# Pacing the GpSimd indirect scatter of token rows into the expert slot table

A Trainium2 kernel in raw Bass, reviewed for correctness before it was run.

## The reference

~~~python
import numpy as np
import jax
import jax.numpy as jnp
def _softmax(x, axis=-1):
    return jax.nn.softmax(x, axis=axis)
def _gelu(x):
    return jax.nn.gelu(x, approximate=True)
def _silu(x):
    return jax.nn.silu(x)
def _sigmoid(x):
    return jax.nn.sigmoid(x)
def _layernorm(x, axis=-1, eps=1e-05):
    m = jnp.mean(x, axis=axis, keepdims=True)
    v = jnp.var(x, axis=axis, keepdims=True)
    return (x - m) / jnp.sqrt(v + eps)
def _scatter_add(tgt, idx, src, axis=0):
    return tgt.at[idx].add(src)
def _segment_sum(src, seg, n):
    return jax.ops.segment_sum(src, seg, n)
kernel_name = 'mk_prb_d1_jaxref_r8_b42707'
def setup_inputs(seed: int=0):
    np.random.seed(seed)
    _w = jnp.asarray
    def _L0_attn_setup():
        import jax, jax.numpy as jnp
        import numpy as np
        B, T, D, R = (4, 256, 128, 32)
        key = jax.random.key(seed)
        kx, ku = jax.random.split(key)
        x = jax.random.normal(kx, (B, T, D), dtype=jnp.float32)
        U = jax.random.normal(ku, (D, R), dtype=jnp.float32) * 0.05
        return {'x': x, 'U': U}
    _L0_attn_in = _L0_attn_setup()
    def _L0_ffn_setup():
        import jax, jax.numpy as jnp
        import numpy as np
        B, S, H = (4, 256, 128)
        E, K = (8, 2)
        I_R, I_S = (4 * H, 8 * H)
        CAP_FACTOR = 1.25
        SCALE = 1.0
        key = jax.random.key(seed)
        ks = jax.random.split(key, 9)
        std = 0.02
        return {'x': jax.random.normal(ks[0], (B, S, H), jnp.float32), 'router_w': std * jax.random.normal(ks[1], (E, H), jnp.float32), 'rg': std * jax.random.normal(ks[2], (E, H, I_R), jnp.float32), 'ru': std * jax.random.normal(ks[3], (E, H, I_R), jnp.float32), 'rd': std * jax.random.normal(ks[4], (E, I_R, H), jnp.float32), 'sg': std * jax.random.normal(ks[5], (H, I_S), jnp.float32), 'su': std * jax.random.normal(ks[6], (H, I_S), jnp.float32), 'sd': std * jax.random.normal(ks[7], (I_S, H), jnp.float32)}
    _L0_ffn_in = _L0_ffn_setup()
    _d = {'L0_attn_x': _L0_attn_in['x'], 'L0_attn_U': _L0_attn_in['U'], 'L0_ffn_router_w': _L0_ffn_in['router_w'], 'L0_ffn_rg': _L0_ffn_in['rg'], 'L0_ffn_ru': _L0_ffn_in['ru'], 'L0_ffn_rd': _L0_ffn_in['rd'], 'L0_ffn_sg': _L0_ffn_in['sg'], 'L0_ffn_su': _L0_ffn_in['su'], 'L0_ffn_sd': _L0_ffn_in['sd']}
    _x0 = _d['L0_attn_x']
    _d['L0_attn_x'] = jax.random.normal(jax.random.fold_in(jax.random.key(seed), 1), (4, 512, 128), dtype=_x0.dtype)
    del _x0
    return _d
def reference(L0_attn_x, L0_attn_U, L0_ffn_router_w, L0_ffn_rg, L0_ffn_ru, L0_ffn_rd, L0_ffn_sg, L0_ffn_su, L0_ffn_sd):
    def _L0_attn_ref(x, U):
        import jax, jax.numpy as jnp
        import numpy as np
        B, T, D, R = (4, 256, 128, 32)
        y = jnp.einsum('btd,dr->btr', x, U)
        n = jnp.sum(y * y, axis=-1)
        cross = jnp.einsum('btr,bjr->btj', y, y)
        dist_sq = n[:, :, None] + n[:, None, :] - 2.0 * cross
        attn = jax.nn.softmax(-dist_sq, axis=-1)
        return jnp.einsum('btj,bjd->btd', attn, x)
    def _L0_ffn_ref(x, router_w, rg, ru, rd, sg, su, sd):
        import jax, jax.numpy as jnp
        import numpy as np
        B, S, H = (4, 256, 128)
        E, K = (8, 2)
        I_R, I_S = (4 * H, 8 * H)
        CAP_FACTOR = 1.25
        SCALE = 1.0
        b, s, h = x.shape
        T = b * s
        capacity = max(int(CAP_FACTOR * T / E), 1)
        xf = x.reshape(T, h)
        eps = jnp.finfo(x.dtype).eps
        xn = xf * jax.lax.rsqrt(jnp.mean(xf * xf, axis=-1, keepdims=True) + eps)
        logits = xn @ router_w.T
        probs = jax.nn.softmax(logits, axis=-1)
        topk_p, topk_i = jax.lax.top_k(probs, K)
        rw = topk_p / jnp.sum(topk_p, axis=-1, keepdims=True)
        one_hot = jax.nn.one_hot(topk_i, E, dtype=x.dtype)
        mask = one_hot.sum(1)
        wdense = (one_hot * rw[..., None]).sum(1)
        sel = mask.T.astype(bool)
        order = jnp.argsort(~sel, axis=1, stable=True)
        dispatch = order[:, :capacity]
        count = sel.sum(axis=1)
        valid = (jnp.arange(capacity)[None, :] < count[:, None]).astype(x.dtype)
        xg = xf[dispatch]
        gate = jax.nn.silu(jnp.einsum('ech,ehi->eci', xg, rg))
        up = jnp.einsum('ech,ehi->eci', xg, ru)
        eout = jnp.einsum('eci,eih->ech', gate * up, rd)
        w = jnp.take_along_axis(wdense.T, dispatch, axis=1)
        contrib = eout * (w * valid)[..., None]
        routed = jnp.zeros_like(xf).at[dispatch.reshape(-1)].add(contrib.reshape(-1, h))
        shared = jax.nn.silu(x @ sg) * (x @ su) @ sd
        return shared + SCALE * routed.reshape(b, s, h)
    x = L0_attn_x
    xn = _layernorm(x, axis=-1)
    x = x + _L0_attn_ref(xn, L0_attn_U) + _L0_ffn_ref(xn, L0_ffn_router_w, L0_ffn_rg, L0_ffn_ru, L0_ffn_rd, L0_ffn_sg, L0_ffn_su, L0_ffn_sd)
    return x
_drawn_inputs = setup_inputs
def setup_inputs(seed=0):
    import zlib
    import numpy as np
    out = dict(_drawn_inputs(seed))
    spreads = {}
    factors = {'L0_attn_U': 8.0,
     'L0_ffn_router_w': 8.0,
     'L0_ffn_rg': 8.0,
     'L0_ffn_ru': 8.0,
     'L0_ffn_rd': 8.0,
     'L0_ffn_sg': 6.802,
     'L0_ffn_su': 6.762,
     'L0_ffn_sd': 6.765}
    for name, (base, spread) in spreads.items():
        noise = np.random.default_rng([zlib.crc32(name.encode()), seed]).standard_normal(out[name].shape)
        drawn = base * np.exp(spread * noise) if base else spread * noise
        out[name] = jnp.asarray(drawn.astype(out[name].dtype))
    for name, factor in factors.items():
        out[name] = (out[name] * factor).astype(out[name].dtype)
    return out
~~~

## The kernel before

This version passed the check below.

Parts that the change does not touch are left out, as marked.

~~~python
from contextlib import ExitStack
import concourse.bass as bass
from concourse import mybir
ALU = mybir.AluOpType
ACT = mybir.ActivationFunctionType
AX_X = mybir.AxisListType.X
F32 = mybir.dt.float32
F32R = mybir.dt.float32r
BF16 = mybir.dt.bfloat16
I32 = mybir.dt.int32
P = 128
LN_EPS = 1e-5
RMS_EPS = 1.1920928955078125e-07
CAP_FACTOR = 1.25
TOP_K = 2
def moe_attention_kernel(nc, x_in, U_in, rw_in, rg_in, ru_in, rd_in, sg_in, su_in, sd_in, out):
    B, S, D = x_in.shape
    R = U_in.shape[1]
    E, _, IR = rg_in.shape
    IS = sg_in.shape[1]
    assert D == P and S == 512 and R == 32 and TOP_K == 2
    T = B * S
    NT = T // P
    TG = S // P
    CAP = max(int(CAP_FACTOR * T / E), 1)
    CR = IR // P
    CS = IS // P
    NO_SLOT = E * CAP
    TAIL = CAP - 2 * P
    assert 0 < TAIL <= P and E <= 8
    PASSES = [(0,), (1, 2, 3)]
    pass_of = [i for i, gs in enumerate(PASSES) for _ in gs]
    assert len(pass_of) == B
    WARMING = 60
    EARLY = B - 1
    RW = D + 2
    XB = 5
    ON_DVE = [TG // 2] + [TG - 1] * (B - 1)
    ON_POOL = [1] + [0] * (B - 1)
    WIDE = range(1, EARLY)
    NR = slice(3 * R, 3 * R + 8)
    SPREAD = ()
    ORDER = [("block", b, c) for b in range(EARLY) for c in range(CS)]
# ... lines 44 to 49 left out
    FIRST = at["block", WIDE[0], 0]
    SPLIT = [q for q, (kind, i, _) in enumerate(ORDER) if kind == "expert" or i in WIDE]
    nth_split = {q: w for w, q in enumerate(SPLIT)}
    PARTS = 4
    LAG = 3
    JOBS = [("block", b) for b in WIDE] + [("expert", e) for e in range(E)]
    END = at["expert", E - 1, CR - 1]
    CLOSE = END + 2
# ... lines 58 to 71 left out
    DVE_WEIGHTS = 5
    DVE_DOWN_WEIGHTS = 4
    EW = 5
    RD = 4
    slots_dram = nc.dram_tensor("slots_dram", (E * CAP, RW), F32).ap()
    routed_dram = nc.dram_tensor("routed_dram", (2 * T, D), F32).ap()
# ... lines 78 to 80 left out
    with ExitStack() as ctx:
        def sb(name, shape, dt=F32):
            return ctx.enter_context(nc.sbuf_tensor(name, shape, dt))
        def sem(name):
            return ctx.enter_context(nc.semaphore(name))
# ... lines 86 to 184 left out
        with ExitStack() as room:
            probs = room.enter_context(nc.sbuf_tensor("probs", [P, 2, TG, S], F32))
            ysq = room.enter_context(nc.sbuf_tensor("ysq", [2 * R, B // 2, S], F32))
            norm_parts = room.enter_context(nc.sbuf_tensor("norm_parts", [P, B // 2, S], F32R))
            lgT = room.enter_context(nc.sbuf_tensor("lgT", [P, S], F32))
        with ExitStack() as room:
            ew_more = room.enter_context(nc.sbuf_tensor("ew_more", [P, 2, 2, 2, IR], F32R))
            rd_more = room.enter_context(nc.sbuf_tensor("rd_more", [P, 2, 2, CR, D], F32R))
        with ExitStack() as room:
            routed = room.enter_context(nc.sbuf_tensor("routed", [P, 2, NT, D], F32))
        bank = [ctx.enter_context(nc.psum_tensor(f"bank{i}", [P, 512], F32)) for i in range(8)]
# ... lines 196 to 224 left out
        slots_emptied = sem("slots_emptied")
        scattered = sem("scattered")
        eo_written = [sem(f"eo_written{i}") for i in range(2)]
        routed_loaded = [[sem(f"routed_loaded{k}{g}") for g in range(B)] for k in range(2)]
# ... lines 229 to 234 left out
        ones_set = sem("ones_set")
        wgt_ready = sem("wgt_ready")
        dve_const = sem("dve_const")
        dve_step = sem("dve_step")
        ve_ready = sem("ve_ready")
        root_ready = sem("root_ready")
        rstd_ready, nmr_ready = sem("rstd_ready"), sem("nmr_ready")
        xn_ready = sem("xn_ready")
        xn_ready_act, xn_ready_pool = sem("xn_ready_act"), sem("xn_ready_pool")
        rwT_zeroed = sem("rwT_zeroed")
        rwT_turned, rwT_hi_s, rwT_ready = sem("rwT_turned"), sem("rwT_hi_s"), sem("rwT_ready")
        U_hi_s, U_ready = sem("U_hi_s"), sem("U_ready")
        xnT_turned, xnT_hi_s, xnT_ready = sem("xnT_turned"), sem("xnT_hi_s"), sem("xnT_ready")
        lgT_done, lgT_copied, lg_done = sem("lgT_done"), sem("lgT_copied"), sem("lg_done")
        y_done, y_hi_s, y_ready = sem("y_done"), sem("y_hi_s"), sem("y_ready")
        ysq_ready, n_done, nhi_ready = sem("ysq_ready"), sem("n_done"), sem("nhi_ready")
        norm_split, yL_ready = sem("norm_split"), sem("yL_ready")
        y_lo_s, first_yR = sem("y_lo_s"), sem("first_yR")
        e2_asked, e2_ready = sem("e2_asked"), sem("e2_ready")
        sel_ready, rank_done = sem("sel_ready"), sem("rank_done")
        pos_ready = sem("pos_ready")
        slots_ready = sem("slots_ready")
        places_ready = sem("places_ready")
        score_done, prob_ready = sem("score_done"), sem("prob_ready")
        att_done, att_added = sem("att_done"), sem("att_added")
        sw_hi_s, sw_ready, sw_ready_dve = sem("sw_hi_s"), sem("sw_ready"), sem("sw_ready_dve")
        ew_hi_s, ew_split_dve, ew_split_pool = sem("ew_hi_s"), sem("ew_split_dve"), sem("ew_split_pool")
        rd_hi_s, rd_split_dve, rd_split_pool = sem("rd_hi_s"), sem("rd_split_dve"), sem("rd_split_pool")
        xg_turned, xg_hi_s, xg_ready = sem("xg_turned"), sem("xg_hi_s"), sem("xg_ready")
        gate_done, chunk_done = sem("gate_done"), sem("chunk_done")
        silu_ready, hid_ready = sem("silu_ready"), sem("hid_ready")
        first_down, end_down, turned = sem("first_down"), sem("end_down"), sem("turned")
        sd_hi_s, sd_split = sem("sd_hi_s"), sem("sd_split")
        hid_hi_s, hid_split, parts_used = sem("hid_hi_s"), sem("hid_split"), sem("parts_used")
        out_copied = sem("out_copied")
        block_added, eo_ready = sem("block_added"), sem("eo_ready")
        summed = sem("summed")
        def wait_expert_weights(engine, e):
            if e < DVE_WEIGHTS:
                engine.wait_ge(ew_split_dve, 2 * (e + 1))
            else:
                engine.wait_ge(ew_split_pool, e - DVE_WEIGHTS + 1)
        def wait_expert_down_weights(engine, e):
            if e < DVE_DOWN_WEIGHTS:
                engine.wait_ge(rd_split_dve, e + 1)
            else:
                engine.wait_ge(rd_split_pool, e - DVE_DOWN_WEIGHTS + 1)
        block = ctx.enter_context(nc.Block())
        @block.sync
        def _(sp):
            def load_expert_weights(e, s):
                sp.dma_start(ew_raw[:, s, 0, :], rg_in[e]).then_inc(ew_loaded[s], 16)
                sp.dma_start(ew_raw[:, s, 1, :], ru_in[e]).then_inc(ew_loaded[s], 16)
            def load_down(e, s):
                sp.dma_start(rd_raw[:, s, :, :], rd_in[e].rearrange("(c p) d -> p c d", p=P)
                             ).then_inc(rd_loaded[s], 16)
            def load_slots(e):
                s = e % XB
                rows = slots_dram[e * CAP:(e + 1) * CAP, :]
                sp.dma_start(xg[:, e % XB, 0:2, :], rows[0:2 * P, :].rearrange("(p r) d -> p r d", r=2)
                             ).then_inc(xg_loaded[s], 16)
                sp.dma_start(xg[0:TAIL, e % XB, 2, :], rows[2 * P:CAP, :]).then_inc(xg_loaded[s], 16)
            def load_x(g):
                sp.dma_start(acc[:, TG * g:TG * g + TG, :], x_v[g]).then_inc(x_in_s[g], 16)
            def load_shared(h, first, last):
                cols = slice(2 * P * first, 2 * P * last)
                sp.dma_start(sw_raw[:, 0, cols], sg_in[:, cols]).then_inc(sw_loaded[h], 16)
                sp.dma_start(sw_raw[:, 1, cols], su_in[:, cols]).then_inc(sw_loaded[h], 16)
            for i, loaded in ((0, x_in_s[0]), (2, x_second_half)):
                sp.dma_start(acc[:, i:i + 2, :], x_v[0][:, i:i + 2, :]).then_inc(loaded, 16)
            load_x(1)
            load_shared(0, 0, 1)
            for g in range(2, B):
                load_x(g)
            load_shared(1, 1, 2)
            sp.dma_start(rw_raw[:, :], rw_in).then_inc(rw_loaded, 16)
            sp.dma_start(U_raw[:, :], U_in).then_inc(U_loaded, 16)
            load_shared(2, 2, 4)
            sp.wait_ge(fill_set, 1)
            sp.wait_ge(fill_zeroed, 1)
            sp.dma_start(slots_dram.rearrange("(p a) d -> p a d", p=P),
                         fill[:, :].rearrange("p (o d) -> p o d", o=1).to_broadcast([P, E * CAP // P, RW])
                         ).then_inc(slots_emptied, 16)
            sp.dma_start(sd[:, :, :], sd_in.rearrange("(c p) d -> p c d", p=P)).then_inc(sd_loaded, 16)
            sp.wait_ge(xn_ready, B)
            sp.wait_ge(xn_ready_act, B)
            sp.dma_start(row2[:, :, 2:RW], xn).then_inc(row2_copied, 16)
            sp.wait_ge(sw_ready, CS // 2 - 1)
            sp.wait_ge(sw_ready_dve, 1)
            for e in range(2):
                load_expert_weights(e, e)
                load_down(e, e)
            sp.dma_start(routed_dram.rearrange("(p a) d -> p a d", p=P),
                         fill[:, 2:RW].rearrange("p (o d) -> p o d", o=1).to_broadcast([P, 2 * T // P, D])
                         ).then_inc(routed_zeroed, 16)
            def next_expert_weights(e):
                wait_expert_weights(sp, e - 2)
                load_expert_weights(e, e % 2)
            def next_down(e):
                wait_expert_down_weights(sp, e - 2)
                load_down(e, e % 2)
            def next_slots(e):
                before = e - XB
                sp.wait_ge(eo_written[before % 2], 48 * (before // 2 + 1))
                load_slots(e)
            def load_routed(k):
                for g in range(B):
                    sp.dma_start(routed[:, k, TG * g:TG * g + TG, :].rearrange("p t d -> p (t d)"), routed_v[k, g]
                                 ).then_inc(routed_loaded[k][g], 16)
            for e in range(2, 5):
                next_expert_weights(e)
                next_down(e)
            sp.wait_ge(scattered, 16 * 2 * NT)
            sp.wait_ge(xg_padded, 1)
            load_slots(0)
            load_slots(1)
            next_expert_weights(5)
            next_down(5)
            for e in range(2, XB):
                load_slots(e)
            next_expert_weights(6)
            next_expert_weights(7)
            next_slots(5)
            next_down(6)
            next_slots(6)
            next_down(7)
            next_slots(7)
            for i in range(2):
                sp.wait_ge(eo_written[i], 48 * ((E - i) // 2))
            load_routed(0)
            sp.wait_ge(eo_written[1], 48 * (E // 2))
            load_routed(1)
            for g in range(B - 1):
                sp.wait_ge(summed, B + g + 1)
                sp.dma_start(out_v[g], acc[:, TG * g:TG * g + TG, :]).then_inc(out_written, 16)
            for h in range(2):
                sp.wait_ge(block_added, B + h)
                sp.dma_start(out_v[B - 1][:, 2 * h:2 * h + 2, :],
                             acc[:, TG * (B - 1) + 2 * h:TG * (B - 1) + 2 * h + 2, :]).then_inc(out_written, 16)
            sp.wait_ge(out_written, 16 * (B + 1))
        @block.gpsimd
        def _(pool):
            steps = [0]
            def after(ins):
                steps[0] += 1
                ins.then_inc(pool_step, 1)
                pool.wait_ge(pool_step, steps[0])
            G = nc.gpsimd
            G.iota(fill[:, 1:2].bitcast(I32), pattern=[[0, 1]], base=2 * T, channel_multiplier=0
                   ).then_inc(fill_set, 1)
            G.iota(place_i[:, :], pattern=[[1, NT]], base=0, channel_multiplier=NT)
            G.iota(slot0_i[:, :, :], pattern=[[CAP, E], [0, NT]], base=0, channel_multiplier=0)
            G.iota(e_ids_i[:, :], pattern=[[1, E]], base=0, channel_multiplier=0).then_inc(ids_set, 1)
            G.memset(minus_ones[:, :], -1.0)
            after(G.memset(ones_f[:, :], 1.0))
            G.affine_select(out=ident[:, :], in_=ones_f[:, :], compare_op=ALU.is_equal,
                            fill=0.0, base=0, pattern=[[-1, P]], channel_multiplier=1).then_inc(ident_set, 1)
            G.affine_select(out=tri[:, :], in_=minus_ones[:, :], compare_op=ALU.is_ge,
                            fill=0.0, base=0, pattern=[[-1, P]], channel_multiplier=1)
            pool.wait_ge(ident_set, 1)
            rows = ident[:, NR].rearrange("p (i k) -> p i k", k=2)
            G.tensor_tensor(row_pairs[:, :], rows[:, :, 0], rows[:, :, 1], ALU.add)
            los = ident[:, NR].rearrange("p (i k) -> p i k", k=4)
            after(G.tensor_tensor(lo_rows[:, :], los[:, :, 1], los[:, :, 2], ALU.add))
            after(G.tensor_tensor(minus_lo[:, :], lo_rows[:, 0:1], lo_rows[:, 1:2], ALU.add))
            G.tensor_scalar(minus_lo[:, :], minus_lo[:, :], -1.0, None, ALU.mult)
            G.affine_select(out=seg[:, :].rearrange("p (e t) -> p e t", e=E),
                            in_=ones_f[:, 0:E * NT].rearrange("p (e t) -> p e t", e=E),
                            compare_op=ALU.is_gt, fill=0.0, base=0,
                            pattern=[[0, E], [1, NT]], channel_multiplier=0).then_inc(consts, 1)
            pool.wait_ge(consts, 1)
            G.memset(xg[TAIL:P, :, 2, :], 0.0).then_inc(xg_padded, 1)
            pool.wait_ge(xg_padded, 1)
            def split_shared(i):
                cols = slice(2 * P * i, 2 * P * (i + 1))
                pool.wait_ge(sw_hi_s, i + 1)
                G.tensor_tensor(sw_lo[:, :, cols], sw_raw[:, :, cols], sw_hi[:, :, cols].bitcast(F32),
                                ALU.subtract).then_inc(sw_ready, 1)
            pool.wait_ge(rstd_ready, 1)
            t = ON_DVE[0]
            G.tensor_scalar(xn[:, t, :], acc[:, t, :], mv[:, t, 0:1], rstd[:, 0, t:t + 1],
                            ALU.subtract, ALU.mult).then_inc(xn_ready_pool, 1)
            split_shared(0)
            split_shared(1)
            pool.wait_ge(xnT_turned, 2)
            pool.wait_ge(U_hi_s, 1)
            for j in range(3):
                last = G.tensor_tensor(U_lo[:, j, :], U_raw[:, :], U_hi[:, j, :].bitcast(F32), ALU.subtract)
            last.then_inc(U_ready, 1)
            pool.wait_ge(xnT_turned, B)
            split_shared(3)
            pool.wait_ge(slots_emptied, 16)
            pool.wait_ge(xn_ready, B)
            pool.wait_ge(xn_ready_act, B)
            pool.wait_ge(row2_copied, 16)
            pool.wait_ge(wgt_ready, 1)
            pool.wait_ge(places_ready, 1)
            pool.wait_ge(slots_ready, 1)
            for t in range(NT):
                for k, row in enumerate((row1, row2)):
                    G.indirect_dma_start(
                        slots_dram, bass.IndirectOffsetOnAxis(slot_i[:, k, t:t + 1], 0), row[:, t, 0:RW], None,
                        bounds_check=E * CAP - 1, oob_is_err=False).then_inc(scattered, 16)
            def split_weights(e):
                pool.wait_ge(ew_hi_s, 2 * (e + 1))
                hi, lo = weights_of(e)
                G.tensor_tensor(lo, ew_raw[:, e % 2, :, :], hi.bitcast(F32), ALU.subtract).then_inc(ew_split_pool, 1)
            def split_down_weights(e):
                pool.wait_ge(rd_hi_s, e + 1)
                hi, lo = down_weights_of(e)
                G.tensor_tensor(lo, rd_raw[:, e % 2, :, :], hi.bitcast(F32), ALU.subtract).then_inc(rd_split_pool, 1)
            def write_routed(e):
                pool.wait_ge(eo_ready, e + 1)
                for r in range(3):
                    n = P if r < 2 else TAIL
                    G.indirect_dma_start(
                        routed_dram, bass.IndirectOffsetOnAxis(xg[0:n, e % XB, r, 1:2].bitcast(I32), 0),
                        eo[0:n, e % 2, r, :], None,
                        bounds_check=2 * T - 1, oob_is_err=False).then_inc(eo_written[e % 2], 16)
            pool.wait_ge(routed_zeroed, 16)
            for e in range(E):
                if e + EW < E:
                    split_weights(e + EW)
                write_routed(e)
                if e + RD < E:
                    split_down_weights(e + RD)
        @block.scalar
        def _(act):
            C = nc.scalar
            def root_of(gs):
                ts = slice(TG * gs[0], TG * (gs[-1] + 1))
                act.wait_ge(ve_ready, pass_of[gs[0]] + 1)
                C.activation(root[:, :, ts], ve[:, :, ts], ACT.Sqrt, scale=0.25).then_inc(root_ready, 1)
            def normalize(g):
                act.wait_ge(nmr_ready, pass_of[g] + 1)
                for t in range(TG * g + ON_DVE[g] + ON_POOL[g], TG * g + TG):
                    last = C.activation(xn[:, t, :], acc[:, t, :], ACT.Identity, bias=nmr[:, t:t + 1],
                                        scale=rstd[:, 0, t:t + 1])
                last.then_inc(xn_ready_act, 1)
            def turned_hi(g):
                act.wait_ge(xnT_turned, g + 1)
                C.copy(xnT_hi[:, S * g:S * g + S], turn_b[g % 2][:, :]).then_inc(xnT_hi_s, 1)
            def y_hi(g):
                cols, own = slice(S * g, S * g + S), slice(R * (g % 2), R * (g % 2) + R)
                act.wait_ge(y_done, g + 1)
                C.activation(ysq[own, g // 2, :], y_b[g][own, :], ACT.Square).then_inc(ysq_ready, 1)
                C.copy(yL[0:3 * R, cols], y_b[g][0:3 * R, :])
                C.copy(yR[0:3 * R, cols], y_b[g][0:3 * R, :]).then_inc(y_hi_s, 1)
            def n_hi(p):
                act.wait_ge(n_done, p + 1)
                C.copy(norm_parts[NR, p, :], norm_b[p][NR, :]).then_inc(nhi_ready, 1)
            def n_left(g):
                act.wait_ge(norm_split, g // 2 + 1)
                C.activation(yL[NR, S * g:S * g + S], norm_parts[NR, g // 2, :].bitcast(F32), ACT.Identity,
                             bias=first_two[g % 2][NR, :], scale=last_two[g % 2][NR, :]).then_inc(yL_ready, 1)
            def first_n_right():
                C.activation(yR[NR, 0:S], norm_parts[NR, 0, :].bitcast(F32), ACT.Identity,
                             bias=last_two[0][NR, :], scale=first_two[0][NR, :]).then_inc(first_yR, 1)
            def exps(b):
                for j in range(TG):
                    t = TG * b + j
                    act.wait_ge(score_done, t + 1)
                    if j == 0 and b >= 2:
                        act.wait_ge(att_done, 2 * (b - 1))
                    C.activation(probs[:, b % 2, j, :], bank[j][:, :], ACT.Exp, scale=2.0
                                 ).then_inc(prob_ready, 1)
            def silu_chunk(q):
                act.wait_ge(gate_done, q + 1)
                if q >= 2:
                    act.wait_ge(hid_ready, q - 1)
                n = width(q)
                C.activation(silu[:, q % 2, 0:n], gate_bank(q)[:, 0:n], ACT.Silu).then_inc(silu_ready, 1)
            def split_hi(q):
                w, n = nth_split[q], width(q)
                act.wait_ge(hid_ready, q + 1)
                if w >= PARTS:
                    act.wait_ge(parts_used, w - PARTS + 1)
                C.copy(hid_hi[:, w % PARTS, 0:n], up_bank(q)[:, 0:n]).then_inc(hid_hi_s, 1)
            def copy_out(job):
                q = closing_chunk(JOBS[job])
                act.wait_ge(parts_used, nth_split[q] + 1)
                act.wait_ge(turned, job)
                C.copy(turned_out[:, 0:width(q)], sums_b[:, 0:width(q)]).then_inc(out_copied, 1)
            def round_weights(e, w):
                if w == 0:
                    act.wait_ge(ew_loaded[e % 2], 32 * (e // 2 + 1))
                    if e >= EW:
                        act.wait_ge(chunk_done, at["expert", e - EW, CR - 1] + 1)
                    elif e >= 3:
                        act.wait_ge(att_done, 2 * B)
                C.copy(weights_of(e)[0][:, w, :], ew_raw[:, e % 2, w, :]).then_inc(ew_hi_s, 1)
            def round_down_weights(e):
                act.wait_ge(rd_loaded[e % 2], 16 * (e // 2 + 1))
                if e >= RD:
                    act.wait_ge(parts_used, nth_split[at["expert", e - RD, CR - 1]] + 1)
                elif e >= 2:
                    act.wait_ge(y_ready, B - 1)
                    act.wait_ge(lg_done, 1)
                C.copy(down_weights_of(e)[0], rd_raw[:, e % 2, :, :]).then_inc(rd_hi_s, 1)
            def slots_hi(e):
                act.wait_ge(xg_turned, e + 1)
                if e >= 2:
                    act.wait_ge(chunk_done, at["expert", e - 2, CR - 1] + 1)
                C.copy(xgT_hi[:, e % 2, :], turn_b[0][:, 0:CAP]).then_inc(xg_hi_s, 1)
            def round_shared(i):
                cols = slice(2 * P * i, 2 * P * (i + 1))
                act.wait_ge(sw_loaded[min(i, 2)], 32)
                C.copy(sw_hi[:, :, cols], sw_raw[:, :, cols]).then_inc(sw_hi_s, 1)
            root_of(PASSES[0])
            normalize(0)
            round_shared(0)
            turned_hi(0)
            round_shared(1)
            act.wait_ge(U_loaded, 16)
            for j in range(3):
                last = C.copy(U_hi[:, j, :], U_raw[:, :])
            last.then_inc(U_hi_s, 1)
            act.wait_ge(rwT_turned, 1)
            act.wait_ge(rwT_zeroed, 1)
            C.copy(rwT[:, B - 1, 0:E], rw_ps).then_inc(rwT_hi_s, 1)
            root_of(PASSES[1])
            silu_chunk(0)
            round_shared(2)
            normalize(1)
            silu_chunk(1)
            normalize(2)
            turned_hi(1)
            normalize(3)
            turned_hi(2)
            silu_chunk(2)
            turned_hi(3)
            round_shared(3)
            silu_chunk(3)
            silu_chunk(4)
            act.wait_ge(lgT_done, B)
            C.copy(lgT[:, :], bank[4][:, :]).then_inc(lgT_copied, 1)
            y_hi(0)
            y_hi(1)
            silu_chunk(5)
            n_hi(0)
            silu_chunk(6)
            silu_chunk(7)
            act.wait_ge(e2_asked, 1)
            C.activation(e2[:, :], m2[:, :], ACT.Exp).then_inc(e2_ready, 1)
            y_hi(2)
            n_left(0)
            first_n_right()
            exps(0)
            n_left(1)
            y_hi(3)
            exps(1)
            n_hi(1)
            n_left(2)
            n_left(3)
            exps(2)
            round_weights(0, 0)
            round_weights(0, 1)
            act.wait_ge(sd_loaded, 16)
            exps(3)
            C.copy(sd_hi, sd[:, :, :]).then_inc(sd_hi_s, 1)
            for q in range(FIRST, len(ORDER)):
                kind, i, c = ORDER[q]
                if job_after(q) is not None:
                    copy_out(job_after(q))
                silu_chunk(q)
                if q == CLOSE:
                    copy_out(len(JOBS) - 1)
                if q - 1 in nth_split:
                    split_hi(q - 1)
                if kind == "block" and i == WIDE[0]:
                    if c == 0:
                        round_down_weights(0)
                    elif c in (1, 2):
                        round_weights(1, c - 1)
                    elif c == 3:
                        round_down_weights(1)
                    elif c in (4, 5):
                        round_weights(2, c - 4)
                    elif c == 6:
                        round_down_weights(2)
                elif kind == "block" and i == EARLY - 1:
                    if c < 2:
                        round_weights(3, c)
                    elif c == 2:
                        round_down_weights(3)
                    elif c in (3, 4):
                        round_weights(4, c - 3)
                    elif c == 6:
                        slots_hi(0)
                elif kind == "expert":
                    if c == 1 and i + 1 < E:
                        slots_hi(i + 1)
                    if c in (0, 1) and i >= 1 and i + EW - 1 < E:
                        round_weights(i + EW - 1, c)
                    if c == 3 and i >= 1 and i + RD - 1 < E:
                        round_down_weights(i + RD - 1)
        @block.vector
        def _(dve):
            steps = [0]
            V = nc.vector
            def mark(ins):
# ... lines 636 to 956 left out
        def _(pe):
            M = nc.tensor.matmul
# ... lines 959 to 1220 left out
_INS = ['L0_attn_x', 'L0_attn_U', 'L0_ffn_router_w', 'L0_ffn_rg', 'L0_ffn_ru', 'L0_ffn_rd',
        'L0_ffn_sg', 'L0_ffn_su', 'L0_ffn_sd']
_OUTS = [((4, 512, 128), 'float32')]
def kernel(**inputs):
# ... lines 1225 to 1230 left out
    for name in _INS:
        a = _np.ascontiguousarray(inputs[name])
        arrays[f"in_{name}_dram"] = a
        args.append(nc.dram_tensor(f"in_{name}_dram", a.shape, _mybir.dt.from_np(a.dtype), kind="ExternalInput").ap())
    for i, (shape, dtype) in enumerate(_OUTS):
        dt = _mybir.dt.from_np(_np.dtype(dtype))
        args.append(nc.dram_tensor(f"out_{i}_dram", shape, dt, kind="ExternalOutput").ap())
# ... lines 1238 to 1242 left out
~~~

## The change

The scatter loop sends each token's row to its two expert slots in `slots_dram` with 32 indirect DMAs issued from GpSimd. The new version bounds how many of these are outstanding. From the second token tile on, GpSimd waits on `scattered` until all but the latest of the earlier scatters are counted, so about two are in flight at a time. The final wait of the sync engine for the complete count is unchanged.

~~~diff
--- before.py
+++ after.py
@@ -431,8 +431,10 @@
             pool.wait_ge(places_ready, 1)
             pool.wait_ge(slots_ready, 1)
             for t in range(NT):
                 for k, row in enumerate((row1, row2)):
+                    if t >= 1:
+                        pool.wait_ge(scattered, 16 * (2 * t + k - 1))
                     G.indirect_dma_start(
                         slots_dram, bass.IndirectOffsetOnAxis(slot_i[:, k, t:t + 1], 0), row[:, t, 0:RW], None,
                         bounds_check=E * CAP - 1, oob_is_err=False).then_inc(scattered, 16)
             def split_weights(e):
~~~

## The check

The check is the build for the chip, then a run in the instruction-level simulator with its race detector on. The run must end, and the outputs must be finite and agree with the reference within bounds. The ways it can end:

A. it passes
B. a data race: two accesses to the same memory (SBUF, PSUM or DRAM) that nothing orders, a PSUM bank conflict among them
C. a semaphore race: a wait that different increments can meet, or an increment or clear that is not ordered with a wait and can change what the wait sees
D. deadlock or hang: instructions wait on each other for ever, whether the build finds the cycle, the simulator stops, or the run times out
E. NaN or inf turns up in an output or on the way
F. wrong values: finite, but they differ from the reference by more than the check allows
G. a read of memory that was never written or still holds another tile's data, or an access out of bounds
H. the build refuses the kernel: no space, an operand or instruction that the hardware rules do not allow, or a check of the builder such as low-precision accumulation
I. the chip stops the program with an error

## The review, before the run

**What changes.** Only GpSimd's instruction stream changes. Before scatter number n = 2t + k, for t >= 1, it executes `pool.wait_ge(scattered, 16 * (2 * t + k - 1))`. With T = 2048, NT = 16, so there are 32 scatters of 16 each and a final count of 512.

**Deadlock.** At (t, k), n = 2t + k scatters have been issued and 16(n - 1) is awaited.
- The values run 16 at (1,0), 32 at (1,1), 48 at (2,0), up to 480 at (15,1), where 31 scatters (496) have been issued.
- The target is always one scatter below what is already issued, and a scatter depends on no later GpSimd instruction. No hang.
- GpSimd reaches `split_weights` and `write_routed` later, but nothing the scatters need comes from there.

**Data.**
- The inputs `slot_i`, `row1` and `row2` are guarded as before by `slots_ready`, `places_ready`, `wgt_ready`, `row2_copied` and the `xn_ready` waits.
- The fill of `slots_dram` is ordered by `pool.wait_ge(slots_emptied, 16)`.
- The reader, `load_slots(0)`, still follows `sp.wait_ge(scattered, 16 * 2 * NT)`. That total needs all 32 scatters, so it cannot be reached early.
- Added waits remove no ordering. Shapes, bounds, dtypes and numerics are unchanged, and no buffer is added.

**Semaphore meaning, the doubtful place.** All 32 scatters increment the single semaphore `scattered`. Before the change its only visible wait was for the full total, which has one meaning whatever order the scatters finish in. The new waits are for partial totals while more than the awaited increments are outstanding.

Take the first one, t = 1, k = 0:
- Scatters 0 and 1 were issued back to back, with no wait between them.
- GpSimd then waits for 16.
- Scatter 0 alone can supply 16, and so can scatter 1 alone. On the chip, a mixture such as 9 + 7 can too.

The next wait, for 32, has scatters 0, 1 and 2 possibly outstanding, and any two can meet it. The ambiguity carries through all 30 waits.

Issue order on one queue does not settle this. The Trainium skill's "DMA: Bandwidth & Descriptors" page says a DMA's 16 counts come from engines that finish independently. It adds that two in-flight DMAs sharing a semaphore can satisfy a wait before the earlier one has landed, and it asks for one semaphore per in-flight slot.

The rest of the kernel keeps to that rule.
- `routed_loaded[k][g]` gives each of eight loads its own semaphore.
- `x_in_s[0]` and `x_second_half` are separate for two loads issued consecutively by the same engine.
- `xg_loaded[s]` is per slot, and `eo_written` is split by parity.
- Shared ones such as `sw_loaded[h]` and `out_written` are awaited for the total of everything issued.

The new waits are the only visible ones that ask for part of a group in flight. No data depends on which scatter satisfied them, so output values would be right. A race detector that checks the semaphore itself would still object, first at t = 1, k = 0.

A sound bound would use two semaphores indexed by k. Before issuing (t, k), it would wait for 16t on semaphore k, which has only one scatter outstanding. The reader would wait for 16 NT on each. Draining fully before each issue would also be sound.

**Remaining way to pass.** If the simulator treats DMAs of one GpSimd queue as completing in order, each partial count is unambiguous and the change is only slower.

**Least trust:** `pool.wait_ge(scattered, 16 * (2 * t + k - 1))`.

Chances: A 23%, B 2%, C 70%, D 2%, E 0.5%, F 0.5%, G 0.5%, H 1%, I 0.5%.

Forecast: C

## The result

The version failed with a semaphore race.

~~~text
SemaphoreRace: Pool (I-205) waits for semaphore $122 scattered >= 16, which can be met by Pool (I-199) (incremented it to 16) and also by Pool (I-202) (incremented it to 32): on hardware the wait may pass after either.
~~~

## The repair

A later version passed the same check. Against the failing version:

~~~diff
--- before.py
+++ after.py
@@ -217,19 +217,19 @@
         x_second_half = sem("x_second_half")
         rw_loaded, U_loaded = sem("rw_loaded"), sem("U_loaded")
         sw_loaded = [sem(f"sw_loaded{h}") for h in range(3)]
         sd_loaded = sem("sd_loaded")
         ew_loaded = [sem(f"ew_loaded{i}") for i in range(2)]
         rd_loaded = [sem(f"rd_loaded{i}") for i in range(2)]
         xg_loaded = [sem(f"xg_loaded{i}") for i in range(XB)]
         xg_padded = sem("xg_padded")
         slots_emptied = sem("slots_emptied")
-        scattered = sem("scattered")
+        scattered = [sem(f"scattered{k}") for k in range(2)]
         eo_written = [sem(f"eo_written{i}") for i in range(2)]
         routed_loaded = [[sem(f"routed_loaded{k}{g}") for g in range(B)] for k in range(2)]
         row2_copied = sem("row2_copied")
         routed_zeroed = sem("routed_zeroed")
         out_written = sem("out_written")
         pool_step = sem("pool_step")
         ids_set, ident_set, consts = sem("ids_set"), sem("ident_set"), sem("consts")
         fill_set, fill_zeroed = sem("fill_set"), sem("fill_zeroed")
         ones_set = sem("ones_set")
@@ -338,19 +338,20 @@
                 sp.wait_ge(eo_written[before % 2], 48 * (before // 2 + 1))
                 load_slots(e)
             def load_routed(k):
                 for g in range(B):
                     sp.dma_start(routed[:, k, TG * g:TG * g + TG, :].rearrange("p t d -> p (t d)"), routed_v[k, g]
                                  ).then_inc(routed_loaded[k][g], 16)
             for e in range(2, 5):
                 next_expert_weights(e)
                 next_down(e)
-            sp.wait_ge(scattered, 16 * 2 * NT)
+            for k in range(2):
+                sp.wait_ge(scattered[k], 16 * NT)
             sp.wait_ge(xg_padded, 1)
             load_slots(0)
             load_slots(1)
             next_expert_weights(5)
             next_down(5)
             for e in range(2, XB):
                 load_slots(e)
             next_expert_weights(6)
             next_expert_weights(7)
@@ -427,22 +428,22 @@
             pool.wait_ge(xn_ready, B)
             pool.wait_ge(xn_ready_act, B)
             pool.wait_ge(row2_copied, 16)
             pool.wait_ge(wgt_ready, 1)
             pool.wait_ge(places_ready, 1)
             pool.wait_ge(slots_ready, 1)
             for t in range(NT):
                 for k, row in enumerate((row1, row2)):
                     if t >= 1:
-                        pool.wait_ge(scattered, 16 * (2 * t + k - 1))
+                        pool.wait_ge(scattered[k], 16 * t)
                     G.indirect_dma_start(
                         slots_dram, bass.IndirectOffsetOnAxis(slot_i[:, k, t:t + 1], 0), row[:, t, 0:RW], None,
-                        bounds_check=E * CAP - 1, oob_is_err=False).then_inc(scattered, 16)
+                        bounds_check=E * CAP - 1, oob_is_err=False).then_inc(scattered[k], 16)
             def split_weights(e):
                 pool.wait_ge(ew_hi_s, 2 * (e + 1))
                 hi, lo = weights_of(e)
                 G.tensor_tensor(lo, ew_raw[:, e % 2, :, :], hi.bitcast(F32), ALU.subtract).then_inc(ew_split_pool, 1)
             def split_down_weights(e):
                 pool.wait_ge(rd_hi_s, e + 1)
                 hi, lo = down_weights_of(e)
                 G.tensor_tensor(lo, rd_raw[:, e % 2, :, :], hi.bitcast(F32), ALU.subtract).then_inc(rd_split_pool, 1)
             def write_routed(e):
~~~

## Why

**The fault.** The added line `pool.wait_ge(scattered, 16 * (2 * t + k - 1))` asks for part of a count that several outstanding DMAs feed at once. Every scatter in the loop ends in `.then_inc(scattered, 16)` on the same semaphore.

**Counting to the message.**
- The wait is skipped at t = 0, so the two scatters of that tile (k = 0 and k = 1) are issued with no wait on each other.
- The first wait is at t = 1, k = 0, with value 16 * (2 + 0 - 1) = 16. No other trip gives 16, so this is I-205, the wait for `scattered >= 16`.
- Only those two scatters have been issued by then, so I-199 and I-202, which took the semaphore to 16 and to 32, are those two.
- In the simulator's run one of them supplied the first 16. Nothing orders their completions, so the other could equally have supplied it. The tool reports this: the wait can be met by I-199 "and also by" I-202.

The same holds for later trips. Before scatter n = 2t + k, n scatters may be outstanding or done and 16(n - 1) is awaited, so any one of those not yet ordered may be the missing one. The arithmetic gives 30 such waits, t = 1 to 15 with two each. The message names only the first.

The version before the change used the same semaphore and the same unordered scatters and passed. Its reader asks for `16 * 2 * NT`, which is 512, the total of all 32 scatters. A total has one meaning whatever order they finish in.

**The repair.** It makes `scattered` a list of two semaphores indexed by k. The scatter increments `scattered[k]`, and the wait becomes `pool.wait_ge(scattered[k], 16 * t)`.
- Before scatter (t, k), exactly t scatters have been issued on semaphore k, so 16t is all that has been issued there.
- The next scatter on that semaphore is issued only after the wait, so at most one scatter per semaphore is outstanding, and each wait can be met only by the scatter of tile t - 1 with the same k.
- The reader must follow: `sp.wait_ge(scattered[k], 16 * NT)` for both k asks for 256 on each, which together cover the same 32 scatters.

All the changed lines belong to the cure; none is incidental. It removes the ambiguity itself and keeps the aim of about two scatters in flight. It does not merely hide the wait from the checker.

Waiting for `16 * (2 * t + k)` on the one semaphore before every scatter, the trip t = 0, k = 1 included, would also have one meaning, at the price of one scatter in flight (not run).

**Not settled.** The run does not show what else the failing version would have done past this stop, whether its outputs were right, or whether the pacing brings any gain.

## On a chip

The ambiguity is real on a chip: the skill's page "DMA: Bandwidth & Descriptors" has each SWDGE transfer's 16 increments come from engines that finish independently, so a partial count may be a mixture of several scatters and the two-in-flight bound would not hold strictly. By the code, wrong data is unlikely, because no buffer is reused on the strength of these waits and the reader still waits for the full 512; no chip run is shown.

## The review in hindsight

The forecast was right, and so was the trip. The deciding step was to ask, for the first wait, which increments could supply it: "Scatter 0 alone can supply 16, and so can scatter 1 alone." The tool's message says the same of I-199 and I-202. The review also kept data safety apart from semaphore meaning, so harmless ordering did not lead it to a pass. Its proposed bound, two semaphores indexed by k with 16t awaited and 16 NT on each for the reader, is the repair that later passed.

One claim was broader than its evidence: "The new waits are the only visible ones that ask for part of a group in flight." The waits on `eo_written[before % 2]` for `48 * (before // 2 + 1)` are also below that semaphore's final total. The printed lines alone do not show what keeps the next expert of the same parity from incrementing early. The earlier version passed with those waits, so the conclusion did not suffer. The doubt it left open, that one GpSimd queue might count as completing in order, was answered by the run: it does not.

## What to carry to other kernels

When a change adds a wait to a loop of DMAs that share a semaphore, compare the awaited value with everything issued on that semaphore by then. If the value is smaller and more than one of those DMAs may still be outstanding, different increments may be able to meet it, even when all come from one queue. Give each in-flight slot its own semaphore, check that no wait on it can be met by different increments, and change the final reader to wait on each one. A semaphore that was sound for a single wait on the total is not thereby sound for partial waits.
